# A change to a kernel

A Trainium2 kernel in raw Bass. Each change is traced through the code before it is run; then its result is given, and at the end why.

## The reference

~~~python
import numpy as np
import jax
import jax.numpy as jnp
def _softmax(x, axis=-1):
    return jax.nn.softmax(x, axis=axis)
def _gelu(x):
    return jax.nn.gelu(x, approximate=True)
def _silu(x):
    return jax.nn.silu(x)
def _sigmoid(x):
    return jax.nn.sigmoid(x)
def _layernorm(x, axis=-1, eps=1e-05):
    m = jnp.mean(x, axis=axis, keepdims=True)
    v = jnp.var(x, axis=axis, keepdims=True)
    return (x - m) / jnp.sqrt(v + eps)
def _scatter_add(tgt, idx, src, axis=0):
    return tgt.at[idx].add(src)
def _segment_sum(src, seg, n):
    return jax.ops.segment_sum(src, seg, n)
kernel_name = 'mk_sandwich_d1_jaxref_r4_83e46d'
def setup_inputs(seed: int=0):
    np.random.seed(seed)
    _w = jnp.asarray
    def _L0_attn_setup():
        import jax, jax.numpy as jnp
        import numpy as np
        D_MODEL = 256
        NUM_HEADS = 16
        HEAD_DIM = D_MODEL // NUM_HEADS
        key = jax.random.key(seed)
        ks = jax.random.split(key, 5)
        B, S = (1, 1024)
        scale = 0.02
        return {'x': jax.random.normal(ks[0], (B, S, D_MODEL), dtype=jnp.float32), 'w_q': jax.random.normal(ks[1], (D_MODEL, D_MODEL), dtype=jnp.float32) * scale, 'w_k': jax.random.normal(ks[2], (D_MODEL, D_MODEL), dtype=jnp.float32) * scale, 'w_v': jax.random.normal(ks[3], (D_MODEL, D_MODEL), dtype=jnp.float32) * scale, 'w_o': jax.random.normal(ks[4], (D_MODEL, D_MODEL), dtype=jnp.float32) * scale}
    _L0_attn_in = _L0_attn_setup()
    def _L0_ffn_setup():
        import jax, jax.numpy as jnp
        import numpy as np
        DIM = 256
        def _reference_tuple_inner(x, W_r, W_k, W_v, mu_r, mu_k):
            B, T, C = x.shape
            x_prev = jnp.concatenate([jnp.zeros((B, 1, C), x.dtype), x[:, :-1, :]], axis=1)
            xr = mu_r * x + (1.0 - mu_r) * x_prev
            xk = mu_k * x + (1.0 - mu_k) * x_prev
            r = jax.nn.sigmoid(jnp.einsum('btc,dc->btd', xr, W_r))
            k = jnp.einsum('btc,dc->btd', xk, W_k)
            k_act = jnp.square(jax.nn.relu(k))
            out = r * jnp.einsum('btc,dc->btd', k_act, W_v)
            new_state = x[:, -1, :]
            return (out, new_state)
        key = jax.random.key(seed)
        ks = jax.random.split(key, 6)
        B, T, C = (8, 512, DIM)
        x = jax.random.normal(ks[0], (B, T, C), dtype=jnp.float32)
        s = 1.0 / np.sqrt(C)
        W_r = jax.random.uniform(ks[1], (C, C), jnp.float32, -s, s)
        W_k = jax.random.uniform(ks[2], (C, C), jnp.float32, -s, s)
        W_v = jax.random.uniform(ks[3], (C, C), jnp.float32, -s, s)
        mu_r = jax.random.uniform(ks[4], (C,), jnp.float32)
        mu_k = jax.random.uniform(ks[5], (C,), jnp.float32)
        return {'x': x, 'W_r': W_r, 'W_k': W_k, 'W_v': W_v, 'mu_r': mu_r, 'mu_k': mu_k}
    _L0_ffn_in = _L0_ffn_setup()
    _d = {'L0_attn_x': _L0_attn_in['x'], 'L0_attn_w_q': _L0_attn_in['w_q'], 'L0_attn_w_k': _L0_attn_in['w_k'], 'L0_attn_w_v': _L0_attn_in['w_v'], 'L0_attn_w_o': _L0_attn_in['w_o'], 'L0_ffn_W_r': _L0_ffn_in['W_r'], 'L0_ffn_W_k': _L0_ffn_in['W_k'], 'L0_ffn_W_v': _L0_ffn_in['W_v'], 'L0_ffn_mu_r': _L0_ffn_in['mu_r'], 'L0_ffn_mu_k': _L0_ffn_in['mu_k']}
    _x0 = _d['L0_attn_x']
    _d['L0_attn_x'] = jax.random.normal(jax.random.fold_in(jax.random.key(seed), 1), (8, 1024, 256), dtype=_x0.dtype)
    del _x0
    return _d
def reference(L0_attn_x, L0_attn_w_q, L0_attn_w_k, L0_attn_w_v, L0_attn_w_o, L0_ffn_W_r, L0_ffn_W_k, L0_ffn_W_v, L0_ffn_mu_r, L0_ffn_mu_k):
    def _L0_attn_ref(x, w_q, w_k, w_v, w_o):
        import jax, jax.numpy as jnp
        import numpy as np
        D_MODEL = 256
        NUM_HEADS = 16
        HEAD_DIM = D_MODEL // NUM_HEADS
        B, S, _ = x.shape
        q = x @ w_q.T
        k = x @ w_k.T
        v = x @ w_v.T
        q = q.reshape(B, S, NUM_HEADS, HEAD_DIM)
        k = k.reshape(B, S, NUM_HEADS, HEAD_DIM)
        v = v.reshape(B, S, NUM_HEADS, HEAD_DIM)
        scale = HEAD_DIM ** (-0.5)
        scores = jnp.einsum('bqhd,bkhd->bhqk', q, k) * scale
        weights = jax.nn.softmax(scores, axis=-1)
        out = jnp.einsum('bhqk,bkhd->bqhd', weights, v)
        concat = out.reshape(B, S, D_MODEL)
        return concat @ w_o.T
    def _L0_ffn_ref(x, W_r, W_k, W_v, mu_r, mu_k):
        import jax, jax.numpy as jnp
        import numpy as np
        DIM = 256
        def _reference_tuple_inner(x, W_r, W_k, W_v, mu_r, mu_k):
            B, T, C = x.shape
            x_prev = jnp.concatenate([jnp.zeros((B, 1, C), x.dtype), x[:, :-1, :]], axis=1)
            xr = mu_r * x + (1.0 - mu_r) * x_prev
            xk = mu_k * x + (1.0 - mu_k) * x_prev
            r = jax.nn.sigmoid(jnp.einsum('btc,dc->btd', xr, W_r))
            k = jnp.einsum('btc,dc->btd', xk, W_k)
            k_act = jnp.square(jax.nn.relu(k))
            out = r * jnp.einsum('btc,dc->btd', k_act, W_v)
            new_state = x[:, -1, :]
            return (out, new_state)
        return _reference_tuple_inner(x, W_r, W_k, W_v, mu_r, mu_k)[0]
    x = L0_attn_x
    x = x + _layernorm(_L0_attn_ref(_layernorm(x, axis=-1), L0_attn_w_q, L0_attn_w_k, L0_attn_w_v, L0_attn_w_o), axis=-1)
    x = x + _layernorm(_L0_ffn_ref(_layernorm(x, axis=-1), L0_ffn_W_r, L0_ffn_W_k, L0_ffn_W_v, L0_ffn_mu_r, L0_ffn_mu_k), axis=-1)
    return x
_drawn_inputs = setup_inputs
def setup_inputs(seed=0):
    import zlib
    import numpy as np
    out = dict(_drawn_inputs(seed))
    spreads = {}
    factors = {}
    for name, (base, spread) in spreads.items():
        noise = np.random.default_rng([zlib.crc32(name.encode()), seed]).standard_normal(out[name].shape)
        drawn = base * np.exp(spread * noise) if base else spread * noise
        out[name] = jnp.asarray(drawn.astype(out[name].dtype))
    for name, factor in factors.items():
        out[name] = (out[name] * factor).astype(out[name].dtype)
    return out
~~~

## The kernel

This version passes the check below. Parts that the changes do not touch are left out, as marked.

~~~python
from contextlib import ExitStack
import concourse.bass as bass
import numpy as np
from concourse import mybir
F32 = mybir.dt.float32
F32R = mybir.dt.float32r
BF16 = mybir.dt.bfloat16
I32 = mybir.dt.int32
ALU = mybir.AluOpType
ACT = mybir.ActivationFunctionType
AX = mybir.AxisListType
B, S, D, H = 8, 1024, 256, 16
EPS = 1e-5
SCALE = 0.25
RANGE = 40.0
STEPS, RATE = 31.0, 0.6
ONES2 = float(np.array([0x3F803F80], np.uint32).view(np.float32)[0])
Q_RUNS = ((0, 0, 3), (3, 0, 2), (5, 0, 1))
K_RUNS = ((0, 0, 2), (2, 0, 2), (4, 0, 1), (5, 2, 1))
W_NAMES = ("wq", "wk", "wv", "wo", "wkf", "wvf", "wr")
class Engine:
    def __init__(self, sem):
        self.sem, self.n, self.queue = sem, 0, []
    def op(self, fn, *waits):
        self.n += 1
        self.queue.append((fn, waits, self.sem, 1))
        return (self.sem, self.n)
    def last(self):
        return (self.sem, self.n)
    def quiet(self, fn, *waits):
        self.queue.append((fn, waits, None, 0))
    def dma(self, fn, counter, *waits):
        counter[1] += 16
        self.queue.append((fn, waits, counter[0], 16))
        return (counter[0], counter[1])
def sandwich_kernel(nc, x, wpack, consts, out):
    with ExitStack() as ctx:
        def sb(name, shape, dt=F32):
            return ctx.enter_context(nc.sbuf_tensor(name, shape, dt))
        def sem(name):
            return ctx.enter_context(nc.semaphore(name))
        WH = sb("WH", [128, 7, 2, 256], F32R)
        WL = sb("WL", [128, 7, 2, 256], F32R)
# ... lines 44 to 46 left out
        ones = sb("ones", [128, 1])
        half = sb("half", [128, 8])
        xA = sb("xA", [128, 8, 256])
        xB = [sb(f"xB{i}", [128, 4, 256]) for i in range(2)]
        xnT = [sb(f"xnT{i}", [128, 2, 1024], F32R) for i in range(2)]
        A = sb("A", [128, 1024])
        Bf = [sb(f"B{i}", [128, 1024], F32R) for i in range(2)]
        C = [sb(f"C{i}", [128, 1024], F32R) for i in range(2)]
        Z = sb("Z", [128, 2, 516])
        CC = sb("CC", [128, 4, 256])
        On = [sb(f"On{i}", [128, 512]) for i in range(2)]
        parts = [[sb(f"p{i}{j}", [128, 512], BF16) for j in range(3)] for i in range(2)]
        parts.append([CC[:, :, :].rearrange("p t c -> p (t c)").bitcast(BF16)[:, j * 512:j * 512 + 512]
                      for j in range(3)])
        parts.append([Z[:, :, :].rearrange("p a b -> p (a b)").bitcast(BF16)[:, j * 512:j * 512 + 512]
                      for j in range(3)])
        scratch = [sb(f"scratch{i}", [128, 512]) for i in range(3)]
        QS = [sb(f"QS{i}", [99, 4, 1024], BF16) for i in range(4)]
        KS = [sb(f"KS{i}", [99, 4, 1024], BF16) for i in range(4)]
        PT = [sb(f"PT{i}", [128, 4, 512]) for i in range(2)]
        V = [sb(f"V{i}", [128, 8, 16, 17]) for i in range(2)]
# ... lines 68 to 79 left out
        mx = sb("mx", [128, 32])
        PS = [ctx.enter_context(nc.psum_tensor(f"S{i}", [128, 2, 512], F32)) for i in range(2)]
        PO = [ctx.enter_context(nc.psum_tensor(f"O{i}", [128, 512], F32)) for i in range(2)]
        PM = [ctx.enter_context(nc.psum_tensor(f"M{i}", [128, 512], F32)) for i in range(2)]
        pe, act, dve, pool = (Engine(sem(f"s_{n}")) for n in ("pe", "act", "dve", "pool"))
        sp = Engine(None)
        s_const = [sem("s_const"), 0]
        s_w = [[sem(f"s_w{i}"), 0] for i in range(4)]
        s_xa = [[sem(f"s_xa{i}"), 0] for i in range(2)]
        s_xb = [[sem(f"s_xb{i}"), 0] for i in range(2)]
        s_out = [[sem(f"s_out{i}"), 0] for i in range(2)]
        s_qk = [[sem(f"s_qk{i}"), 0] for i in range(4)]
        s_scr = [[sem(f"s_scr{i}"), 0] for i in range(4)]
        scr = nc.dram_tensor("scr", [2, 16, 3, 16, 1024], BF16, kind="Internal").ap()
        stored, scr_read = {}, {}
        g_pe, g_dve, g_sp = sem("g_pe"), sem("g_dve"), sem("g_sp")
        state = {"xA_read": None, "qk_read": None, "ln1": [None, None]}
        x_here = {}
        def load_xa(b):
            for g in range(2):
                x_here[b, g] = sp.dma(lambda e, g=g: e.dma_start(
                    xA[:, 4 * g:4 * g + 4, :], x[b, g * 512:g * 512 + 512, :].rearrange("(t p) c -> p t c", p=128)),
                    s_xa[g], state["xA_read"])
        load_xa(0)
        sp.dma(lambda e: e.dma_start(ident[:, :], consts[:, 0:128]), s_const)
        sp.dma(lambda e: e.dma_start(mask[:, :], consts[:, 128:256]), s_const)
        c_here = sp.dma(lambda e: e.dma_start(mu[:, :], wpack[:, 3584:3588]), s_const)
        stage = {}
        xb_flat = [xB[i][:, :, :].rearrange("p t c -> p (t c)") for i in range(2)]
        for dst, names in ((A, ("wq", "wk")), (xb_flat[0], ("wv", "wo")), (xb_flat[1], ("wkf", "wvf")),
                           (On[0], ("wr",))):
            n = W_NAMES.index(names[0])
            tok = sp.dma(lambda e, dst=dst, n=n, k=len(names): e.dma_start(
                dst[:, 0:512 * k], wpack[:, 512 * n:512 * (n + k)]), s_w[n // 2])
            for k, name in enumerate(names):
                stage[name] = (dst[:, 512 * k:512 * k + 512], tok)
        pool.op(lambda e: e.memset(ones[:, :], 1.0))
        half_set = pool.op(lambda e: e.memset(half[:, :], -0.5))
        rows_set = {}
        def shift_rows(i):
            t = pool.op(lambda e: e.memset(KS[i][96:99, :, :].bitcast(F32), ONES2), pool.last())
            rows_set[i] = pool.op(lambda e: e.memset(QS[i][96:99, :, :].bitcast(F32), 0.0), t)
        for i in range(2):
            v_ones = dve.op(lambda e, i=i: e.memset(V[i][:, :, :, 16:17], 1.0))
        for i in range(2):
            po_set = dve.op(lambda e, i=i: e.memset(PO[i][:, :], 1.0))
        misc_free = [[], []]
        turn = [0]
        def misc():
            k = turn[0] % 2
            turn[0] += 1
            return k, PM[k], misc_free[k]
        scratch_free = [[], [], []]
        lent = [0]
        def borrow():
            k = lent[0] % 3
            lent[0] += 1
            return k, scratch[k], scratch_free[k]
        copier = ["act"]
        def copy(dst, src, *waits):
            if copier[0] == "act":
                return act.op(lambda e: e.activation(dst, src, ACT.Copy), *waits)
            return dve.op(lambda e: e.tensor_copy(dst, src), *waits)
        def products(o, lhs, rhs, c, first):
            for n, (i, j) in enumerate(((0, 0), (0, 1), (1, 0))):
                fn = lambda e, i=i, j=j, n=n: e.matmul(o, lhs(i), rhs(j), start=(c == 0 and n == 0),
                                                       stop=(c == 1 and n == 2))
                if c == 1 and n == 2:
                    return pe.op(fn)
                pe.quiet(fn, *(first if n == 0 else ()))
            return None
        def weight(name, c, cols=slice(0, 256)):
            n = W_NAMES.index(name)
            return lambda i: (WH, WL)[i][:, n, c, cols]
        v_ready = {}
        v_read = {}
        qk_ready = {}
        quad_done = {}
        part_read = [[], [], [], []]
        xnt_ready = {}
        ln1_r = {}
        def ln1_stats(b, g):
            ts = range(4 * g, 4 * g + 4)
            toks = [dve.op(lambda e, t=t: e.bn_stats(st[:, t, :], xA[:, t, :]), x_here[b, g]) for t in ts]
            for t, k in zip(ts, toks):
                d = dve.op(lambda e, t=t: e.bn_aggr(mv[:, t, :], st[:, t, :]), k)
            cols = slice(4 * g, 4 * g + 4)
            p = pool.op(lambda e, cols=cols: e.tensor_scalar(ve[:, cols], mv[:, cols, 1], EPS, None, ALU.add),
                        d)
            ln1_r[g] = pool.op(lambda e, cols=cols: e.tensor_tensor(rs1[:, cols], ve[:, cols], half[:, cols],
                                                                    ALU.pow), p, half_set)
        def ln1_norm(b, g):
            for t in range(4 * g, 4 * g + 4):
                d = dve.op(lambda e, t=t: e.tensor_scalar(xA[:, t, :], xA[:, t, :], mv[:, t, 0:1],
                                                          rs1[:, t:t + 1], ALU.subtract, ALU.mult), ln1_r[g])
            state["ln1"][g] = d
        def p_turn(b, c, g):
            def run():
                k, m, free = misc()
                for t in range(4):
                    fn = lambda e, t=t: e.transpose(m[:, t * 128:t * 128 + 128],
                                                    xA[:, 4 * g + t, c * 128:c * 128 + 128], ident[:, :])
                    if t < 3:
                        pe.quiet(fn, state["ln1"][g], c_here, *free)
                    else:
                        p = pe.op(fn)
                cols = slice(g * 512, g * 512 + 512)
                d = copy(xnT[0][:, c, cols], m[:, :], p, state["qk_read"])
                d = dve.op(lambda e: e.tensor_tensor(xnT[1][:, c, cols], m[:, :], xnT[0][:, c, cols].bitcast(F32),
                                                     ALU.subtract), d)
                misc_free[k] = [d]
                xnt_ready[b, c, g] = d
                state["xA_read"] = p
            return run
        def p_qk(b, i, mt, n):
            def run():
                k, m, free = misc()
                cols = slice(n * 512, n * 512 + 512)
                for c in range(2):
                    if c:
                        yield
                    p = products(m[:, :], weight(("wq", "wk")[i], c, slice(mt * 128, mt * 128 + 128)),
                                 lambda j, c=c: xnT[j][:, c, cols], c,
                                 (xnt_ready[b, 0, n], xnt_ready[b, 1, n], split_of["wk"], *free))
                state["qk_read"] = p
                s, r, s_free = borrow()
                u = i if (b, mt, n) != (0, 0, 1) else 2 + i
                hi, mid, lo = parts[u]
                d = copy(hi[:, :], m[:, :], p, *part_read[u])
                d = dve.op(lambda e: e.tensor_tensor(r[:, :], m[:, :], hi[:, :], ALU.subtract), d, *s_free)
                misc_free[k] = [d]
                d = dve.op(lambda e: e.tensor_copy(mid[:, :], r[:, :]), d)
                q = pool.op(lambda e: e.tensor_tensor(lo[:, :], r[:, :], mid[:, :], ALU.subtract), d,
                            rows_set.get(3))
                scratch_free[s] = [q]
                for j in range(3):
                    tok = sp.dma(lambda e, j=j: e.dma_start(scr[i, 8 * mt:8 * mt + 8, j, :, cols],
                                                            parts[u][j][:, :]), s_scr[u],
                                 d, q, *scr_read.get(mt, []))
                part_read[u] = [tok]
                stored.setdefault((b, mt), {})[u] = tok
            return run
        def p_v(b, g):
            def run():
                k, m, free = misc()
                for t in range(2):
                    if t:
                        yield
                    for c in range(2):
                        rows = slice((2 * g + t) * 128, (2 * g + t) * 128 + 128)
                        p = products(m[:, t * 256:t * 256 + 256], lambda i, c=c, rows=rows: xnT[i][:, c, rows],
                                     weight("wv", c), c, (xnt_ready[b, 0, g // 2], xnt_ready[b, 1, g // 2],
                                                          split_of["wv"], *free))
                d = copy(
                    V[b % 2][:, 2 * g:2 * g + 2, :, 0:16],
                    m[:, :].rearrange("p (t h r) -> p t h r", t=2, h=16), p, v_read.get(b - 2), v_ones)
                misc_free[k] = [d]
                v_ready[b, g] = d
                state["qk_read"] = p
            return run
        def spread(b, qd):
            waits = [*stored[b, qd // 2].values(), quad_done.get((b - 1, qd))]
            for i, (dst, runs) in enumerate(((QS, Q_RUNS), (KS, K_RUNS))):
                for slot, j, n in runs:
                    tok = sp.dma(lambda e, i=i, dst=dst, slot=slot, j=j, n=n: e.dma_start(
                        dst[qd][16 * slot:16 * (slot + n), :, :],
                        scr[i, 4 * qd:4 * qd + 4, j:j + n, :, :].rearrange("h j r n -> (j r) h n")),
                        s_qk[qd], *waits)
            qk_ready[b, qd] = tok
            scr_read[qd // 2] = (scr_read.get(qd // 2, []) + [tok])[-2:]
        C32 = sb("C32", [32, 3, 128], BF16)
        R32 = sb("R32", [32, 2, 128])
        g_d2 = sem("g_d2")
        rows_ready = {}
        gen = [0]
        last_exp = {}
        def maxima(b, qd):
            n = gen[0]
            gen[0] += 1
            exps = list(last_exp.values())
            here = qk_ready[b, qd]
            def on_pe(e):
                for w_ in exps + [here, rows_set[qd]]:
                    e.wait_ge(w_[0], w_[1])
                for u in range(32):
                    j, qt = u // 8, u % 8
                    if u >= 2:
                        e.wait_ge(g_dve, 36 * n + u - 1)
                    for kh in range(2):
                        ins = e.matmul(PS[u % 2][:, kh, :], QS[qd][0:96, j, qt * 128:qt * 128 + 128],
                                       KS[qd][0:96, j, kh * 512:kh * 512 + 512], start=True, stop=True)
                    ins.then_inc(g_pe, 1)
                e.wait_ge(g_dve, 36 * n + 32)
                e.transpose(PS[0][0:32, 0, 0:128], mx[:, 0:32], ident[:, :]).then_inc(g_pe, 1)
                e.wait_ge(g_dve, 36 * n + 36)
                e.wait_ge(g_sp, 48 * (n + 1))
            rows = C32
            tmp = R32
            def on_dve(e):
                for u in range(32):
                    e.wait_ge(g_pe, 33 * n + u + 1)
                    if u == 0 and n:
                        e.wait_ge(g_pe, 33 * n)
                    e.tensor_reduce(mx[:, u:u + 1], PS[u % 2][:, :, :], AX.XY, ALU.max).then_inc(g_dve, 1)
                e.wait_ge(g_pe, 33 * n + 33)
                if n:
                    e.wait_ge(g_sp, 48 * n)
                e.tensor_scalar(tmp[:, 0, :], PS[0][0:32, 0, 0:128], -1.0, None, ALU.mult).then_inc(g_dve, 1)
                e.wait_ge(g_dve, 36 * n + 33)
                e.tensor_copy(rows[:, 0, :], tmp[:, 0, :]).then_inc(g_dve, 1)
                e.wait_ge(g_dve, 36 * n + 34)
                e.tensor_tensor(tmp[:, 1, :], tmp[:, 0, :], rows[:, 0, :], ALU.subtract)\
                    .then_inc(g_dve, 1)
                e.wait_ge(g_dve, 36 * n + 35)
                e.tensor_copy(rows[:, 1, :], tmp[:, 1, :]).then_inc(g_dve, 1)
                e.wait_ge(g_dve, 36 * n + 36)
                e.tensor_tensor(rows[:, 2, :], tmp[:, 1, :], rows[:, 1, :], ALU.subtract)\
                    .then_inc(g_d2, 1)
            def on_sp(e):
                e.wait_ge(g_d2, n + 1)
                e.wait_ge(rows_set[qd][0], rows_set[qd][1])
                for t in range(3):
                    e.dma_start(QS[qd][96 + t:97 + t, :, :].rearrange("a j (q n) -> a (j q) n", n=128),
                                rows[:, t, :]).then_inc(g_sp, 16)
            pe.queue.append((on_pe, "if", None, 0))
            dve.queue.append((on_dve, "if", None, 0))
            sp.queue.append((on_sp, "if", None, 0))
        exp_of, pv_of, s_of = {}, {}, {}
        steps = [(b, qd, hf, kt) for b in range(B) for hf in range(2) for qd in range(4) for kt in range(8)]
        acc_free = [po_set, po_set]
        on_ready, on_read = {}, {}
        def scores(i):
            b, qd, hf, kt = steps[i]
            if kt == 0 and (b, qd) not in rows_ready:
                rows_ready[b, qd] = True
                maxima(b, qd)
            for p in range(2):
                waits = [qk_ready[b, qd], rows_set[qd]]
                if (i - 1, p) in exp_of:
                    waits.append(exp_of[i - 1, p])
                for a in range(2):
                    j = 2 * p + a
                    fn = lambda e, p=p, a=a, j=j: e.matmul(
                        PS[p][:, a, :], KS[qd][0:99, j, kt * 128:kt * 128 + 128],
                        QS[qd][0:99, j, hf * 512:hf * 512 + 512], start=True, stop=True)
                    if a == 0:
                        pe.quiet(fn, *waits)
                    else:
                        s_of[i, p] = pe.op(fn)
                e_fn = lambda e, p=p: e.activation(PT[i % 2][:, 2 * p:2 * p + 2, :], PS[p][:, :, :], ACT.Exp,
                                                   scale=SCALE)
                exp_of[i, p] = act.op(e_fn, s_of[i, p], pv_of.get(i - 2))
                last_exp[p] = exp_of[i, p]
        def values(i):
            b, qd, hf, kt = steps[i]
            g = i // 8
            waits = [exp_of[i, 0], exp_of[i, 1], v_ready[b, kt // 2]]
            if kt == 0:
                waits.append(acc_free[g % 2])
            for j in range(4):
                fn = lambda e, j=j: e.matmul(PO[g % 2][32 * j:32 * j + 17, :], V[b % 2][:, kt, 4 * qd + j, :],
                                             PT[i % 2][:, j, :], start=(kt == 0), stop=(kt == 7))
                if j < 3:
                    pe.quiet(fn, *waits)
                    waits = []
                else:
                    pv_of[i] = pe.op(fn)
            v_read[b] = pv_of[i]
            quad_done[b, qd] = pv_of[i]
            if kt == 7:
                d = dve.op(lambda e: e.tensor_copy(On[g % 2][:, :], PO[g % 2][:, :]), pv_of[i], on_read.get(g - 2))
                acc_free[g % 2] = d
                on_ready[g] = d
        xb_ready = {}
        out_done = [None, None]
        tk = {}
        def load_xb(u):
            b, hf = u // 2, u % 2
            xb_ready[u] = sp.dma(lambda e: e.dma_start(
                xB[hf][:, :, :], x[b, hf * 512:hf * 512 + 512, :].rearrange("(t p) c -> p t c", p=128)),
                s_xb[hf], out_done[hf], split_of["wr"])
        def o_turn(u, qd):
            def run():
                g = 4 * u + qd
                k, m, free = misc()
                for t in range(4):
                    fn = lambda e, t=t: e.transpose(m[:, t * 128:t * 128 + 128],
                                                    On[g % 2][:, t * 128:t * 128 + 128], ident[:, :])
                    if t < 3:
                        pe.quiet(fn, on_ready[g], *free)
                    else:
                        p = pe.op(fn)
                on_read[g] = p
                s = g % 2
                d = dve.op(lambda e: e.reciprocal(rec[:, s, :],
                                                  m[:, :].rearrange("p (h r) -> p h r", r=32)[:, :, 16]), p)
                heads = m[:, :].rearrange("p (t j r) -> p t j r", t=4, j=4)[:, :, :, 0:16]
                over = rec[:, s, :].rearrange("p (t j) -> p t j", t=4).unsqueeze(3).to_broadcast([128, 4, 4, 16])
                dst = CC[:, :, 64 * qd:64 * qd + 64].rearrange("p t (j r) -> p t j r", j=4)
                d = dve.op(lambda e: e.tensor_tensor(dst, heads, over, ALU.mult), d,
                           tk.get("CC_read"), *part_read[2])
                misc_free[k] = [d]
                tk["cc"] = d
            return run
        def turn_half(src, c, ready):
            k, m, free = misc()
            for t in range(4):
                fn = lambda e, t=t: e.transpose(m[:, t * 128:t * 128 + 128],
                                                src[:, t, c * 128:c * 128 + 128], ident[:, :])
                if t < 3:
                    pe.quiet(fn, ready, *free)
                else:
                    p = pe.op(fn)
            return k, m, p
        At = A[:, :].rearrange("p (t c) -> p t c", t=4)
        def o_ct(u, c):
            def run():
                k, m, p = turn_half(CC, c, tk["cc"])
                tk["CC_read"] = p
                cols = slice(c * 512, c * 512 + 512)
                d = copy(Bf[0][:, cols], m[:, :], p, tk.get("B_read"))
                d = dve.op(lambda e: e.tensor_tensor(Bf[1][:, cols], m[:, :], Bf[0][:, cols].bitcast(F32),
                                                     ALU.subtract), d)
                misc_free[k] = [d]
                tk["cT"] = d
            return run
        def token_major(lhs, name, g, ready):
            k, m, free = misc()
            for t in range(2):
                if t:
                    yield
                for c in range(2):
                    cols = slice(c * 512 + (2 * g + t) * 128, c * 512 + (2 * g + t) * 128 + 128)
                    p = products(m[:, t * 256:t * 256 + 256], lambda i, cols=cols: lhs[i][:, cols],
                                 weight(name, c), c, (ready, split_of["wr"], *free))
            return k, m, p
        def norm_stats(g, src, *ready):
            toks = [dve.op(lambda e, t=t: e.bn_stats(sth[:, 2 * g + t, :], src(t)), *ready) for t in range(2)]
            for t in range(2):
                d = dve.op(lambda e, t=t: e.bn_aggr(mvh[:, 2 * g + t, :], sth[:, 2 * g + t, :]), toks[t])
            ts = slice(2 * g, 2 * g + 2)
            p = pool.op(lambda e: e.tensor_scalar(veh[:, ts], mvh[:, ts, 1], EPS, None, ALU.add), d)
            r = pool.op(lambda e: e.tensor_tensor(rsh[:, ts], veh[:, ts], half[:, 0:2], ALU.pow), p)
            return r, d
        def normed(n, dst, src, *waits):
            return dve.op(lambda e: e.tensor_scalar(dst, src, mvh[:, n, 0:1], rsh[:, n:n + 1],
                                                    ALU.subtract, ALU.mult), *waits)
        def o_y(u, g):
            def run():
# ... lines 429 to 441 left out
        def o_x(u, g):
            def run():
                hf = u % 2
                r, d0 = norm_stats(g, lambda t: xB[hf][:, 2 * g + t, :], tk["x1", g])
                yield REST
                for t in range(2):
                    n = 2 * g + t
                    d = normed(n, At[:, n, :], xB[hf][:, n, :], r, d0)
                tk["xn2"] = d
            return run
        def o_z(u, c):
            def run():
                k, m, p = turn_half(At, c, tk["xn2"])
                tk["A_read"] = p
                d = copy(Z[:, c, 1:513], m[:, :], p, tk.get("Z_read"), *(part_read[3] if u == 0 else ()))
                misc_free[k] = [d]
                if u % 2 == 0:
                    d0 = dve.op(lambda e: e.memset(Z[:, c, 0:1], 0.0), tk.get("Z_read"))
                else:
                    d0 = dve.op(lambda e: e.tensor_copy(Z[:, c, 0:1], carry[:, c:c + 1]), tk["carry", c])
                tk["carry", c] = dve.op(lambda e: e.tensor_copy(carry[:, c:c + 1], Z[:, c, 512:513]), d, d0)
                tk["z", c] = [d, d0]
# ... lines 464 to 479 left out
        def o_xk(u, c):
            def run():
                k1, diff = tk["diff", c]
                cols = slice(c * 512, c * 512 + 512)
                k = dve.op(lambda e: e.scalar_tensor_tensor(
                    out=diff[:, :], in0=diff[:, :], scalar=mu[:, 2 + c:3 + c], in1=Z[:, c, 0:512],
                    op0=ALU.mult, op1=ALU.add), tk["xr_made"])
                tk["mixed"] = k
                d = copy(C[0][:, cols], diff[:, :], k, tk.get("C_read"))
                d = dve.op(lambda e: e.tensor_tensor(C[1][:, cols], diff[:, :], C[0][:, cols].bitcast(F32),
                                                     ALU.subtract), d)
                scratch_free[k1] = [d]
                tk["xk"] = d
            return run
        def o_k(u, mt):
            def run():
                k, m, free = misc()
# ... lines 497 to 509 left out
            return run
        def o_act(u, mt):
            def run():
                k1, r, q = tk["sq", mt]
                cols = slice(mt * 512, mt * 512 + 512)
                d = copy(Bf[0][:, cols], r[:, :], q, tk["B_read"])
                d = dve.op(lambda e: e.tensor_tensor(Bf[1][:, cols], r[:, :], Bf[0][:, cols].bitcast(F32),
                                                     ALU.subtract), d)
                scratch_free[k1] = [d]
                tk["kact"] = d
            return run
        def sig_of(u, g):
            if u == 2 * B - 1:
                return PT[0][:, g, :]
            return Z[:, :, :].rearrange("p a b -> p (a b)")[:, g * 512:g * 512 + 512]
        def o_r(u, g):
            def run():
                k, m, p = yield from token_major(Bf, "wr", g, tk["xr"])
                tk["B_read"] = p
                z_free = (tk["mixed"], tk["carry", 0], tk["carry", 1]) if u < 2 * B - 1 else (pv_of[len(steps) - 1],)
                a = act.op(lambda e: e.activation(sig_of(u, g), m[:, :], ACT.Exp, scale=-1.0), p, *z_free)
                misc_free[k] = [a]
                tk["eg", g] = a
            return run
        def o_sig(u, g):
            def run():
                sg = sig_of(u, g)
                d = dve.op(lambda e: e.tensor_scalar(sg, sg, 1.0, None, ALU.add), tk["eg", g])
                tk["sig", g] = dve.op(lambda e: e.reciprocal(sg, sg), d)
            return run
        def o_v(u, g):
            def run():
                k, m, p = yield from token_major(Bf, "wvf", g, tk["kact"])
                tk["B_read"] = p
                cols = slice(g * 512, g * 512 + 512)
                d = dve.op(lambda e: e.tensor_tensor(A[:, cols], m[:, :], sig_of(u, g), ALU.mult), p,
                           tk["sig", g], tk["xr"])
                misc_free[k] = [d]
                tk["Z_read"] = d
                tk["f", g] = d
            return run
        def o_out(u, g):
            def run():
                b, hf = u // 2, u % 2
                r, d0 = norm_stats(g, lambda t: At[:, 2 * g + t, :], tk["f", g])
                yield REST
                for t in range(2):
                    n = 2 * g + t
                    d = normed(n, At[:, n, :], At[:, n, :], r, d0)
                ts = slice(2 * g, 2 * g + 2)
                q = pool.op(lambda e: e.tensor_tensor(xB[hf][:, ts, :], xB[hf][:, ts, :], At[:, ts, :], ALU.add),
                            d)
                tk["A_free"] = q
                if g == 1:
                    out_done[hf] = sp.dma(lambda e: e.dma_start(
                        out[b, hf * 512:hf * 512 + 512, :].rearrange("(t p) c -> p t c", p=128),
                        xB[hf][:, :, :]), s_out[hf], q)
            return run
        REST = -1.0
        EVEN = """P0 P1 P2 Oot3 P3 Oct0 Oct1 Oy0 Oy1 P4 Ox0 Ox1 P5 Oz0 Oz1 Oxr0 Oxr1 Oxk0 Oxk1 P6 P7 Or0 Or1 Osig0 Ok0 Osig1 Ok1 Oact0 Oact1 Ov0 Ov1 Oout0 Oout1"""
        ODD = """P0 P1 P2 Oot3 P3 Oct0 Oct1 Oy0 Oy1 P4 Ox0 Ox1 P5 Oz0 Oz1 Oxr0 Oxr1 Oxk0 Oxk1 P6 P7 Or0 Or1 Osig0 Ok0 Osig1 Ok1 Oact0 Oact1 Ov0 Ov1 Oout0 Oout1"""
        FIRST = """B0 B1 B2 B3 P0 P1 P2 P3 P4 P5 P6 P7"""
        NEW = (11, 19, 27)
        LN1_AT = (4, 6, 15, 17)
        SPREAD_AT = (10, 18, 26)
        COST = {"t": .43, "q": .65, "k": .65, "v": .65, "ot": .43, "ct": .43, "y": .65, "z": .43, "r": .65}
        AHEAD = (("t00", "t10", "t01", "t11", "q00", "k00", "q01", "k01"),
                 ("q10", "k10", "q11", "k11", "v0", "v1", "v2", "v3"))
        LAST = """Oot3 Oct0 Oct1 Oy0 Oy1 Ox0 Ox1 Oz0 Oz1 Oxr0 Oxr1 Or0 Oxk0 Oxk1 Ok0 Ok1 Osig0 Or1 Oact0 Oact1 Osig1 Ov0 Ov1 Oout0 Oout1"""
        def ahead(b, name):
            kind, at = name[0], tuple(int(d) for d in name[1:])
            if kind == "t":
                return p_turn(b, *at)
            if kind == "v":
                return p_v(b, *at)
            return p_qk(b, "qk".index(kind), *at)
        def part(u, word):
            kinds = {"ot": o_turn, "ct": o_ct, "y": o_y, "x": o_x, "z": o_z, "xr": o_xr, "xk": o_xk, "k": o_k,
                     "act": o_act, "r": o_r, "sig": o_sig, "v": o_v, "out": o_out}
            if word[0] in "PB":
                b = u // 2 + 1 if word[0] == "P" else 0
                name = AHEAD[u % 2 if word[0] == "P" else 1][int(word[1:])]
                return (ahead(b, name), COST[name[0]], 1 if name[0] == "t" else 2) if b < B else None
            if word == ".":
                return rest, 0, 1
            at = u - 1
            kind = word[1:-1]
            pieces = 2 if kind in ("y", "k", "r", "v") else 1
            return (kinds[kind](at, int(word[-1])), COST.get(kind, 0), pieces) if at >= 0 else None
        def rest():
            yield REST
        def whole(fn):
            for _ in fn() or ():
                pass
        def in_pieces(todo):
            for fn, cost, pieces in todo:
                yield cost
                for rest in fn() or ():
                    yield REST if rest else cost
        def split_weights(names):
            for name in names:
                n = W_NAMES.index(name)
                src, here = stage[name]
                hi = WH[:, n, :, :].rearrange("p a b -> p (a b)")
                lo = WL[:, n, :, :].rearrange("p a b -> p (a b)")
                d = copy(hi, src, here)
                split_of[name] = dve.op(lambda e, lo=lo, src=src, hi=hi: e.tensor_tensor(lo, src, hi.bitcast(F32),
                                                                                      ALU.subtract), d)
        split_of = {}
        for g in range(2):
            ln1_stats(0, g)
        for g in range(2):
            ln1_norm(0, g)
        split_weights(["wq", "wk"])
        for c in range(2):
            p_turn(0, c, 0)()
        for i in range(2):
            whole(p_qk(0, i, 0, 0))
        for c in range(2):
            p_turn(0, c, 1)()
        load_xa(1)
        for i in range(2):
            whole(p_qk(0, i, 0, 1))
        spread(0, 0)
        spread(0, 1)
        for i in range(4):
            shift_rows(i)
        split_weights(["wv"])
        for g in range(4):
            whole(p_v(0, g))
        k0, m0, f0 = misc()
        k1, m1, f1 = misc()
        for n, m in ((0, m0), (1, m1)):
            for t in range(2):
                for k in range(2):
                    wt = stage[("wq", "wk")[n]][0][:, k * 256 + t * 128:k * 256 + t * 128 + 128]
                    fn = lambda e, m=m, t=t, k=k, wt=wt: e.matmul(m[:, t * 128:t * 128 + 128], wt, wt,
                                                                  start=(k == 0), stop=(k == 1))
                    last = pe.op(fn, stage["wq"][1], *f0, *f1)
        ks, temp, fs = borrow()
        gram = temp[:, 0:256]
        for t in range(2):
            d = dve.op(lambda e, t=t: e.tensor_tensor(gram[:, t * 128:t * 128 + 128],
                                                      m0[:, t * 128:t * 128 + 128], mask[:, :], ALU.mult),
                       last, c_here, *fs)
        d = dve.op(lambda e: e.tensor_tensor(temp[:, 256:512], m1[:, 0:256], gram, ALU.mult), d)
        d = dve.op(lambda e: e.tensor_reduce(gsm[:, 0:2], temp[:, 256:512].rearrange("p (t n) -> p t n", t=2),
                                             AX.X, ALU.add), d)
        last = pe.op(lambda e: e.matmul(m0[:, 0:2], mask[:, :], gsm[:, 0:2], start=True, stop=True), d)
        lim = (RANGE / (SCALE * D)) ** 2
        d = dve.op(lambda e: e.tensor_scalar(gsm[:, 2:4], m0[:, 0:2], lim, None, ALU.is_lt), last)
        last = pe.op(lambda e: e.matmul(m1[0:1, 0:2], ones[:, :], gsm[:, 2:4], start=True, stop=True),
                     d, half_set)
        d = dve.op(lambda e: e.tensor_reduce(gsm[0:1, 4:5], m1[0:1, 0:2], AX.X, ALU.add), last)
        flagged = dve.op(lambda e: e.tensor_scalar(flag[0:1, 0:1], gsm[0:1, 4:5], 255.5, None, ALU.is_lt), d)
        misc_free[0], misc_free[1], scratch_free[ks] = [flagged], [flagged], [flagged]
        split_weights(["wo", "wkf", "wvf", "wr"])
        copier[0] = "dve"
        scores(0)
        for u in range(2 * B):
            b, hf = u // 2, u % 2
            todo = [w for w in (part(u, word) for word in (FIRST if u == 0 else (EVEN, ODD)[hf]).split()) if w is not None]
            rate = max((sum(c * n for _, c, n in todo) + 3 * COST["ot"]) / STEPS, RATE)
            pieces = in_pieces(todo)
            cost, spent = next(pieces, None), 0.0
            for s in range(32):
                i = 32 * u + s
                if i + 1 < len(steps):
                    scores(i + 1)
                values(i)
                if s == 0 and u > 0:
                    load_xb(u - 1)
                if s in NEW:
                    o_turn(u, NEW.index(s))()
                    spent += COST["ot"]
                if cost == REST:
                    cost = next(pieces, None)
                while cost is not None and (cost <= 0 or spent + cost / 2 <= rate * (s + 1) or s == 31):
                    if cost == REST and s < 31:
                        break
                    spent += max(cost, 0.0)
                    cost = next(pieces, None)
                if (u, s) == (0, 12):
                    spread(0, 2)
                    spread(0, 3)
                if u == 0 and s in (2, 3, 4, 5):
                    (ln1_stats, ln1_norm)[s % 2](1, s // 2 - 1)
                if b + 2 < B and (hf, s) == (0, 20):
                    load_xa(b + 2)
                if hf == 1 and s in LN1_AT and b + 2 < B:
                    k = LN1_AT.index(s)
                    (ln1_stats, ln1_norm)[k % 2](b + 2, k // 2)
                if b + 1 < B and hf == 1 and s in SPREAD_AT:
                    spread(b + 1, SPREAD_AT.index(s))
            if b + 1 < B and hf == 1:
                spread(b + 1, 3)
        load_xb(2 * B - 1)
        copier[0] = "act"
        for word in LAST.split():
            whole(part(2 * B, word)[0])
        block = ctx.enter_context(nc.Block())
        def play(e, eng):
            reg = None
            waited = {}
            for fn, waits, sm, by in eng.queue:
                if isinstance(waits, str):
                    if reg is None:
                        e.wait_ge(flagged[0], flagged[1])
                        reg = e.value_load(flag[0:1, 0:1], min_val=0, max_val=1)
# ... lines 719 to 721 left out
                need = {}
                for wt in waits:
                    if wt is not None:
                        key = wt[0].name
                        if need.get(key, (None, 0))[1] < wt[1]:
                            need[key] = wt
                for key, wt in need.items():
                    if waited.get(key, 0) < wt[1]:
                        waited[key] = wt[1]
                        e.wait_ge(wt[0], wt[1])
# ... lines 732 to 735 left out
        def _(e):
            play(e, sp)
            for c in s_scr:
                e.wait_ge(c[0], c[1])
            for hf in range(2):
                e.wait_ge(s_out[hf][0], s_out[hf][1])
        @block.gpsimd
        def _(e):
            play(e, pool)
        @block.scalar
        def _(e):
            play(e, act)
        @block.vector
        def _(e):
            play(e, dve)
        @block.tensor
        def _(e):
            play(e, pe)
def kernel(**inputs):
# ... lines 755 to 758 left out
    def rows(a):
        return _np.ascontiguousarray(_np.asarray(a).T.reshape(2, 128, 256).transpose(1, 0, 2)).reshape(128, 512)
# ... lines 761 to 769 left out
    args = [nc.dram_tensor(n, a.shape, _mybir.dt.from_np(a.dtype), kind="ExternalInput").ap()
            for n, a in arrays.items()]
    args.append(nc.dram_tensor("out_dram", (B, S, D), _mybir.dt.float32, kind="ExternalOutput").ap())
# ... lines 773 to 776 left out
~~~

## The check

Each version is built for the chip and then run in the instruction-level simulator with its race detector on. The run must end, and the outputs must be finite and agree with the reference within bounds. A version can fail by a data race, a semaphore race, a deadlock, NaN or inf, wrong values, a read of memory that it has not written, or a refusal by the build. The simulator fills memory that was never written with NaN and refuses most reads of bytes that still belong to an earlier tile.

## Change 1, to the kernel above

~~~diff
--- before.py
+++ after.py
@@ -89,8 +89,10 @@
         s_xb = [[sem(f"s_xb{i}"), 0] for i in range(2)]
         s_out = [[sem(f"s_out{i}"), 0] for i in range(2)]
         s_qk = [[sem(f"s_qk{i}"), 0] for i in range(4)]
+        s_first = [[sem(f"s_first{i}"), 0] for i in range(2)]
         s_scr = [[sem(f"s_scr{i}"), 0] for i in range(4)]
         scr = nc.dram_tensor("scr", [2, 16, 3, 16, 1024], BF16, kind="Internal").ap()
+        scr_half = [nc.dram_tensor(f"scr{n}", [2, 8, 3, 16, 512], BF16, kind="Internal").ap() for n in range(2)]
         stored, scr_read = {}, {}
         g_pe, g_dve, g_sp = sem("g_pe"), sem("g_dve"), sem("g_sp")
         state = {"xA_read": None, "qk_read": None, "ln1": [None, None]}
@@ -153,7 +155,7 @@
             return lambda i: (WH, WL)[i][:, n, c, cols]
         v_ready = {}
         v_read = {}
-        qk_ready = {}
+        qk_ready, first_ready = {}, {}
         quad_done = {}
         part_read = [[], [], [], []]
         xnt_ready = {}
@@ -165,7 +167,7 @@
                 d = dve.op(lambda e, t=t: e.bn_aggr(mv[:, t, :], st[:, t, :]), k)
             cols = slice(4 * g, 4 * g + 4)
             p = pool.op(lambda e, cols=cols: e.tensor_scalar(ve[:, cols], mv[:, cols, 1], EPS, None, ALU.add),
-                        d)
+                        d, rows_set.get(3))
             ln1_r[g] = pool.op(lambda e, cols=cols: e.tensor_tensor(rs1[:, cols], ve[:, cols], half[:, cols],
                                                                     ALU.pow), p, half_set)
         def ln1_norm(b, g):
@@ -210,11 +212,11 @@
                 misc_free[k] = [d]
                 d = dve.op(lambda e: e.tensor_copy(mid[:, :], r[:, :]), d)
                 q = pool.op(lambda e: e.tensor_tensor(lo[:, :], r[:, :], mid[:, :], ALU.subtract), d,
-                            rows_set.get(3))
+                            rows_set[max(rows_set)])
                 scratch_free[s] = [q]
                 for j in range(3):
-                    tok = sp.dma(lambda e, j=j: e.dma_start(scr[i, 8 * mt:8 * mt + 8, j, :, cols],
-                                                            parts[u][j][:, :]), s_scr[u],
+                    dst = scr_half[n][i, :, j, :, :] if (b, mt) == (0, 0) else scr[i, 8 * mt:8 * mt + 8, j, :, cols]
+                    tok = sp.dma(lambda e, j=j, dst=dst: e.dma_start(dst, parts[u][j][:, :]), s_scr[u],
                                  d, q, *scr_read.get(mt, []))
                 part_read[u] = [tok]
                 stored.setdefault((b, mt), {})[u] = tok
@@ -237,16 +239,22 @@
                 v_ready[b, g] = d
                 state["qk_read"] = p
             return run
-        def spread(b, qd):
+        def spread(b, qd, half=None):
             waits = [*stored[b, qd // 2].values(), quad_done.get((b - 1, qd))]
+            src, cols = scr, slice(0, 1024)
+            if half is not None:
+                src, cols = scr_half[half], slice(512 * half, 512 * half + 512)
             for i, (dst, runs) in enumerate(((QS, Q_RUNS), (KS, K_RUNS))):
                 for slot, j, n in runs:
                     tok = sp.dma(lambda e, i=i, dst=dst, slot=slot, j=j, n=n: e.dma_start(
-                        dst[qd][16 * slot:16 * (slot + n), :, :],
-                        scr[i, 4 * qd:4 * qd + 4, j:j + n, :, :].rearrange("h j r n -> (j r) h n")),
-                        s_qk[qd], *waits)
-            qk_ready[b, qd] = tok
-            scr_read[qd // 2] = (scr_read.get(qd // 2, []) + [tok])[-2:]
+                        dst[qd][16 * slot:16 * (slot + n), :, cols],
+                        src[i, 4 * qd:4 * qd + 4, j:j + n, :, :].rearrange("h j r n -> (j r) h n")),
+                        s_first[qd] if half == 0 else s_qk[qd], *waits)
+            if half == 0:
+                first_ready[qd] = tok
+            else:
+                qk_ready[b, qd] = tok
+                scr_read[qd // 2] = (scr_read.get(qd // 2, []) + [tok])[-2:]
         C32 = sb("C32", [32, 3, 128], BF16)
         R32 = sb("R32", [32, 2, 128])
         g_d2 = sem("g_d2")
@@ -314,7 +322,9 @@
                 rows_ready[b, qd] = True
                 maxima(b, qd)
             for p in range(2):
-                waits = [qk_ready[b, qd], rows_set[qd]]
+                waits = [rows_set[qd], first_ready[qd] if b == 0 and qd < 2 else None]
+                if (b, hf) != (0, 0) or qd > 1 or kt > 3:
+                    waits.append(qk_ready[b, qd])
                 if (i - 1, p) in exp_of:
                     waits.append(exp_of[i - 1, p])
                 for a in range(2):
@@ -347,7 +357,8 @@
             v_read[b] = pv_of[i]
             quad_done[b, qd] = pv_of[i]
             if kt == 7:
-                d = dve.op(lambda e: e.tensor_copy(On[g % 2][:, :], PO[g % 2][:, :]), pv_of[i], on_read.get(g - 2))
+                d = dve.op(lambda e: e.tensor_copy(On[g % 2][:, :], PO[g % 2][:, :]), pv_of[i], on_read.get(g - 2),
+                           split_of["wr"])
                 acc_free[g % 2] = d
                 on_ready[g] = d
         xb_ready = {}
@@ -568,7 +579,7 @@
         REST = -1.0
         EVEN = """P0 P1 P2 Oot3 P3 Oct0 Oct1 Oy0 Oy1 P4 Ox0 Ox1 P5 Oz0 Oz1 Oxr0 Oxr1 Oxk0 Oxk1 P6 P7 Or0 Or1 Osig0 Ok0 Osig1 Ok1 Oact0 Oact1 Ov0 Ov1 Oout0 Oout1"""
         ODD = """P0 P1 P2 Oot3 P3 Oct0 Oct1 Oy0 Oy1 P4 Ox0 Ox1 P5 Oz0 Oz1 Oxr0 Oxr1 Oxk0 Oxk1 P6 P7 Or0 Or1 Osig0 Ok0 Osig1 Ok1 Oact0 Oact1 Ov0 Ov1 Oout0 Oout1"""
-        FIRST = """B0 B1 B2 B3 P0 P1 P2 P3 P4 P5 P6 P7"""
+        FIRST = """B6 B7 B0 B1 B2 B3 P0 P1 P2 P3 P4 P5 P6 P7"""
         NEW = (11, 19, 27)
         LN1_AT = (4, 6, 15, 17)
         SPREAD_AT = (10, 18, 26)
@@ -621,22 +632,23 @@
         for g in range(2):
             ln1_norm(0, g)
         split_weights(["wq", "wk"])
+        for i in range(2):
+            shift_rows(i)
         for c in range(2):
             p_turn(0, c, 0)()
         for i in range(2):
             whole(p_qk(0, i, 0, 0))
+        spread(0, 0, 0)
         for c in range(2):
             p_turn(0, c, 1)()
-        load_xa(1)
         for i in range(2):
             whole(p_qk(0, i, 0, 1))
-        spread(0, 0)
-        spread(0, 1)
-        for i in range(4):
+        spread(0, 0, 1)
+        load_xa(1)
+        spread(0, 1, 0)
+        spread(0, 1, 1)
+        for i in range(2, 4):
             shift_rows(i)
-        split_weights(["wv"])
-        for g in range(4):
-            whole(p_v(0, g))
         k0, m0, f0 = misc()
         k1, m1, f1 = misc()
         for n, m in ((0, m0), (1, m1)):
@@ -663,7 +675,9 @@
         d = dve.op(lambda e: e.tensor_reduce(gsm[0:1, 4:5], m1[0:1, 0:2], AX.X, ALU.add), last)
         flagged = dve.op(lambda e: e.tensor_scalar(flag[0:1, 0:1], gsm[0:1, 4:5], 255.5, None, ALU.is_lt), d)
         misc_free[0], misc_free[1], scratch_free[ks] = [flagged], [flagged], [flagged]
-        split_weights(["wo", "wkf", "wvf", "wr"])
+        split_weights(["wv"])
+        for g in range(2):
+            whole(p_v(0, g))
         copier[0] = "dve"
         scores(0)
         for u in range(2 * B):
@@ -689,6 +703,8 @@
                         break
                     spent += max(cost, 0.0)
                     cost = next(pieces, None)
+                if u == 0 and 3 <= s < 7:
+                    split_weights([W_NAMES[s]])
                 if (u, s) == (0, 12):
                     spread(0, 2)
                     spread(0, 3)
~~~

### Trace

1. The hunks, in order.
 - New semaphores `s_first0` and `s_first1`.
 - New DRAM tensors `scr0` and `scr1`, each [2,8,3,16,512] BF16.
 - New dict `first_ready`.
 - `ln1_stats`: its Pool op also waits `rows_set.get(3)`.
 - `p_qk`: its Pool op waits `rows_set[max(rows_set)]`. Stores of (b,mt)=(0,0) go to `scr_half[n]`.
 - `spread`: gains `half`, a column range, and a choice of `s_first` or `s_qk`.
 - `scores`: waits `first_ready`, with `qk_ready` only where it applies.
 - `values`: the `On` copy waits `split_of["wr"]`.
 - `FIRST`: B6 and B7 are put in front.
 - Prologue: `shift_rows(0)` and `(1)` come earlier, spreads go by half, and `load_xa(1)` comes later. The `wv` split and `p_v` 0..1 follow the gram, and the other splits move to u=0, s=3..6.

2. Half stores. `scr_half[n][i, :, j, :, :]` is [8,16,512], the same shape as the old `scr[i, 8*mt:8*mt+8, j, :, cols]`. The spread source for qd 0 or 1 takes heads 0..7 of 8. In it the j stride is 16*512 and the r stride is 512, so `(j r)` merges. The destination is [16n,4,512]. The shapes agree and stay in bounds.

3. Does `spread(0, 0, 0)` wait for the right stores? `stored[0,0]` is then {0: 48, 1: 48}, from three DMAs of 16 on each of `s_scr[0]` and `s_scr[1]`. After n=1 it also holds u=2 and u=3, because (0,0,1) uses `u = 2 + i`. `spread(0, 0, 1)` and both `spread(0, 1, ...)` calls wait for all four. Seven DMAs raise `s_first[qd]` to 112 and `s_qk[qd]` to 112. Only the totals are waited for, which is the full count the Trainium skill's DMA page asks for. This closes.

4. Scores on half the data. For b=0, hf=0, qd<2, kt<=3, the K columns end at 3*128+128=512 and the Q columns are 0:512. Both lie in half 0, which `first_ready[qd]` covers. For kt=4, `qk_ready` is appended. This closes.

5. Pool order. The first Pool op after `shift_rows(1)` is in `p_qk` and waits `rows_set[1]`. `shift_rows(2)` starts on `pool.last()`. The next Pool op is in `ln1_stats(1, 0)` or `p_qk`, and both wait `rows_set[3]`. This closes.

6. Staging buffers. `On[0]` holds `wr`. It is split at s=6 by two DVE ops, the second waiting on the first. The copy into `On[0]` is emitted at s=7 (i=7, kt=7) and waits `split_of["wr"]`, a key that exists by then. `load_xb(0)` comes at u=1 and waits the same token. The in-order DVE queue puts the `wo`, `wkf` and `wvf` splits before it. `token_major` runs only from u=1. This closes.

7. Are `v_ready[0,2]` and `v_ready[0,3]` emitted in time, now that B6 and B7 (v2, v3) are paced? The work sums to B 6*1.3=7.8, t 4*0.43=1.72 and q/k 4*1.3=5.2, so 14.72. Adding 1.29 and dividing by 31 gives 0.516, so `rate` is 0.6. Each loop pass runs one piece of cost 0.65, under the test `spent + cost / 2 <= rate * (s + 1)`.
 - s=0: 0.325<=0.6, piece 1.
 - s=1: 0.975<=1.2, piece 2, so v2 is done.
 - s=2: 1.625<=1.8, piece 3.
 - s=3: 2.275<=2.4, piece 4, so v3 is done.
 `values(4)` and `values(6)` find their keys, and the matmuls stand earlier on PE. This closes.

8. Are the mt=1 stores still emitted before `spread(0,2)` at `(u, s) == (0, 12)`? B0..B3 are q10, k10, q11 and k11, which are now pieces 5..12. Each `p_qk` has one bare `yield`, between c=0 and c=1, so its stores come in its second piece.
 - s=4: 2.925<=3.0, piece 5, spent 3.25.
 - s=5: 3.575<=3.6, piece 6, spent 3.9.
 - s=6: 4.225<=4.2 is false, so no piece runs.
 - s=7: 4.225<=4.8, piece 7, spent 4.55.
 - s=8: 4.875<=5.4, piece 8, spent 5.2.
 - s=9: 5.525<=6.0, piece 9, spent 5.85.
 - s=10: 6.175<=6.6, piece 10, spent 6.5. The q11 stores are emitted.
 - s=11: `o_turn` adds 0.43 first, giving 6.93. Then 7.255<=7.2 is false.
 - s=12: 7.255<=7.8, piece 11, spent 7.58. Then 7.905<=7.8 is false.
 Only the c=0 matmuls of k11 have been emitted when `spread(0, 2)` and `spread(0, 3)` are called. Piece 12 comes at s=13 (7.905<=8.4).

9. Is the piece count off by one? The initial `next(pieces, None)` only yields B6's cost and runs nothing. The first pass runs v2's t=0, and the second runs t=1 and its copy. So pass n runs piece n, and 11 passes leave k11 half done. With the old `FIRST` k11 was piece 8, which ran long before s=12, so the two pieces each of B6 and B7 cause the shift.

10. Consequence. At s=12 `stored[0, 1]` is {0: the q11 token, 1: the k10 token}. The spreads wait for those and read `scr[1, 8:12, ...]` and `scr[1, 12:16, ...]` over all 1024 columns. Columns 512:1024 of these K heads are written only by k11's three stores, which enter the SP queue later. No earlier batch wrote them, since b=0 is the first.

11. Is this an unordered pair, hence a race? The k11 store takes `*scr_read.get(mt, [])`, and `scr_read[1]` by then holds the final tokens of `spread(0,2)` and `spread(0,3)`. The store therefore waits until both have read. The order is fixed and wrong on every schedule: read first, write afterwards. There is no cycle either, because the spreads need only tokens already emitted.

12. Where the read would land. `KS[2]` and `KS[3]` rows 0..95, columns 512:1024, would receive unwritten DRAM, which the simulator fills with NaN. Scores for qd=2, kt=4 (i=20) would be the first outside `maxima` to read them. That is a later use of the same read.

13. Remaining places. `load_xa(1)` waits for the last `p_turn(0,1,1)` transpose. `xnT` is rewritten by P0..P3 only after the latest `qk_read`, and P0 follows B3 in the sequence. The lines left out of `play` are not needed for the finding.

14. Forecast. The one certain fault is the spread of heads 8..15 at s=12, which reads K columns 512:1024 of `scr` before k11 has stored them. It should show first as a read of never-written memory, with NaN downstream as the alternative label. A race is unlikely because `scr_read` orders the late store.

Verdict before the run: it reads memory that it has not written, or goes out of bounds (chance of passing: 4 in 100).

### Result

The version produced NaN or inf.

~~~text
NonfiniteError: scr has 65536 nan elements, 50%
~~~

## Trying a fix

Steps 8 and 10 found it. The K run `(0, 0, 2)` in `spread(0, 2)` reads 2*4*16*1024 = 131072 elements of `scr`; its unstored columns 512:1024 are the message's 65536 nan elements, 50%. Both spreads must follow k11's stores, in piece 12.

~~~diff
--- before.py
+++ after.py
@@ -706,5 +706,5 @@
                 if u == 0 and 3 <= s < 7:
                     split_weights([W_NAMES[s]])
-                if (u, s) == (0, 12):
+                if (u, s) == (0, 13):
                     spread(0, 2)
                     spread(0, 3)
~~~

At s=13 piece 12 runs before the two spreads, so `stored[0, 1]` holds k11's token and both spreads wait for it. `scores(16)`, the first user of qd 2, is emitted at s=15, so `qk_ready[0, 2]` exists. The slower pacing still emits P0 to P3 by s=16, before `load_xa(2)` at s=20 takes `xA_read`. The remaining risk is a fault in the half spreads or moved splits that the stop hid. Chance of passing: 90 in 100.

The patched version passed the check.

The pass confirms that, with the two spreads at s=13, reads of `scr` find k11's stores. It does not prove each moved split or half spread alone, and the patched version was not run on a chip. The patch cures the fault and gives up only one loop trip of lead for `spread(0, 2)` and `spread(0, 3)`. Moving k11 earlier in `FIRST` would not be enough: v2 and v3 must be emitted before `values(4)` and `values(6)`, so one of q10, k10, q11 and k11 would still end in piece 12, at s=13. The trip stays a fixed number that no line checks against `stored[0, 1]`.

## Why change 1 failed

The rule that decides the case comes from the code: `spread` waits for no stores but those whose tokens `stored[b, qd // 2]` holds when it is called, so a store emitted later is not waited for. In the original kernel the same spread lines were protected by the shorter `FIRST`, where k11 was pieces 7 and 8 and finished at s=8.

A chip would be harmed too (not run): the queued order is fixed by the code, so K would take whatever that DRAM held.

The trace in hindsight. The cause was reached. Steps 8 to 11 decided it, and their piece counts hold when recounted. Step 14 expected a read of never-written memory, with "NaN downstream as the alternative label". The message reports NaN in `scr` itself, the DRAM source named in step 10, and no downstream buffer. The doubts closed in steps 3, 5, 6 and 7 are supported by the patched version's pass in the simulator only. Step 13 set aside the left-out lines of `play`, and the finding does not rest on them.

To carry over. When work is added in front of a paced list, recount the trip at which each later piece emits its stores, and compare it with every fixed trip such as `(u, s) == (0, 12)` that collects their tokens from a dictionary.
